# Clamped Newton factor in the QR iteration, and run-time selection of the two fallback paths (QR redo and extra angle halvings)

A Trainium2 kernel in raw Bass, reviewed for correctness before it was run.

## The reference

~~~python
import numpy as np
import jax
import jax.numpy as jnp
def _softmax(x, axis=-1):
    return jax.nn.softmax(x, axis=axis)
def _gelu(x):
    return jax.nn.gelu(x, approximate=True)
def _silu(x):
    return jax.nn.silu(x)
def _sigmoid(x):
    return jax.nn.sigmoid(x)
def _layernorm(x, axis=-1, eps=1e-05):
    m = jnp.mean(x, axis=axis, keepdims=True)
    v = jnp.var(x, axis=axis, keepdims=True)
    return (x - m) / jnp.sqrt(v + eps)
def _scatter_add(tgt, idx, src, axis=0):
    return tgt.at[idx].add(src)
def _segment_sum(src, seg, n):
    return jax.ops.segment_sum(src, seg, n)
kernel_name = 'mk_cond_seq_d1_seqx_r4_7ba63e'
def setup_inputs(seed: int=0):
    np.random.seed(seed)
    _w = jnp.asarray
    def _rec_inputs():
        import jax
        import jax.numpy as jnp
        _rk = jax.random.key(seed)
        x = -0.0003482 + 1 * jax.random.normal(jax.random.fold_in(_rk, 1), (32, 256, 288), jnp.float32)
        _lenS = 256 - jax.random.randint(jax.random.fold_in(_rk, 7), (32,), 0, max(1, 256 // 4) + 1, jnp.int32)
        _lenS2 = 256 - jax.random.randint(jax.random.fold_in(_rk, 8), (32,), 0, max(1, 256 // 4) + 1, jnp.int32)
        cond_1152 = 0.00257642 + 1.0011 * jax.random.normal(jax.random.fold_in(_rk, 11), (32, 288), jnp.float32)
        return (x, cond_1152)
    x, cond_1152 = _rec_inputs()
    def _L0_cond_setup():
        import jax, jax.numpy as jnp
        import numpy as np
        from jax.scipy.linalg import expm
        N, D, COND_DIM = (288, 64, 288)
        B, T = (16, 256)
        def _rotation(cond, W, b):
            v = jax.nn.silu(cond) @ W.T + b
            iu, ju = jnp.triu_indices(D, k=1)
            A = jnp.zeros((cond.shape[0], D, D), dtype=v.dtype)
            A = A.at[:, iu, ju].set(v).at[:, ju, iu].set(-v)
            return expm(A)
        key = jax.random.key(seed)
        k1, k2, k3, k4, k5 = jax.random.split(key, 5)
        x = jax.random.normal(k1, (B, T, N), dtype=jnp.float32)
        cond = jax.random.normal(k2, (B, COND_DIM), dtype=jnp.float32)
        P = jax.random.normal(k3, (N, D), dtype=jnp.float32)
        n_skew = D * (D - 1) // 2
        bound = 1.0 / np.sqrt(COND_DIM)
        W = jax.random.uniform(k4, (n_skew, COND_DIM), minval=-bound, maxval=bound, dtype=jnp.float32)
        b = jax.random.uniform(k5, (n_skew,), minval=-bound, maxval=bound, dtype=jnp.float32)
        return {'x': x, 'cond': cond, 'P': P, 'W': W, 'b': b}
    _L0_cond_all = _L0_cond_setup()
    _L0_cond_in = {k: v for k, v in _L0_cond_all.items() if k in ('P', 'W', 'b')}
    del _L0_cond_all
    return {'x': x, 'cond_1152': cond_1152, 'L0_cond_P': _L0_cond_in['P'], 'L0_cond_W': _L0_cond_in['W'], 'L0_cond_b': _L0_cond_in['b']}
def reference(x, cond_1152, L0_cond_P, L0_cond_W, L0_cond_b):
    import jax
    import jax.numpy as jnp
    def _L0_cond_ref(x, cond, P, W, b):
        import jax, jax.numpy as jnp
        import numpy as np
        from jax.scipy.linalg import expm
        N, D, COND_DIM = (288, 64, 288)
        B, T = (16, 256)
        def _rotation(cond, W, b):
            v = jax.nn.silu(cond) @ W.T + b
            iu, ju = jnp.triu_indices(D, k=1)
            A = jnp.zeros((cond.shape[0], D, D), dtype=v.dtype)
            A = A.at[:, iu, ju].set(v).at[:, ju, iu].set(-v)
            return expm(A)
        U, _ = jnp.linalg.qr(P)
        R = _rotation(cond, W, b)
        z = jnp.einsum('btn,nd->btd', x, U)
        z_rot = jnp.einsum('btd,bde->bte', z, R)
        x_rot = x + jnp.einsum('btd,nd->btn', z_rot - z, U)
        return x_rot
    x = _L0_cond_ref(x, cond_1152, L0_cond_P, L0_cond_W, L0_cond_b)
    return x
_drawn_inputs = setup_inputs
def setup_inputs(seed=0):
    import zlib
    import numpy as np
    out = dict(_drawn_inputs(seed))
    spreads = {}
    factors = {}
    for name, (base, spread) in spreads.items():
        noise = np.random.default_rng([zlib.crc32(name.encode()), seed]).standard_normal(out[name].shape)
        drawn = base * np.exp(spread * noise) if base else spread * noise
        out[name] = jnp.asarray(drawn.astype(out[name].dtype))
    for name, factor in factors.items():
        out[name] = (out[name] * factor).astype(out[name].dtype)
    return out
~~~

## The kernel before

This version passed the check below.

Parts that the change does not touch are left out, as marked.

~~~python
from contextlib import ExitStack
import concourse.bass as bass
from concourse import mybir
F32 = mybir.dt.float32
F32R = mybir.dt.float32r
BF16 = mybir.dt.bfloat16
I32 = mybir.dt.int32
ALU = mybir.AluOpType
ACT = mybir.ActivationFunctionType
AX = mybir.AxisListType
NB = 32
T = 256
N = 288
D = 64
NC = 3
KC = N // NC
GB = 2
NG = NB // GB
BT = GB * T
NQ = NB // 2
PG = 4
NPG = NQ // PG
Q = 32
JH = Q // 2
BANK = 512
NV = 4
IDLE_START, IDLE_G, IDLE_N0, IDLE_S2, IDLE_S3 = 6, 2, 3, 2, 7
IDLE_B, IDLE_STAGE, IDLE_E, IDLE_F = 2, 4, 6, 3
LEVELS = 3
EXTRA = 10
NORM_LIMIT = 0.5
NEWTON = 6
SWEEPS = 12
GENERAL_NEWTON = 24
NEWTON_TOL = 1e-4
SIGN_MARGIN = 256.0
C2, C3, C4, C5, C6 = 0.0416666571657677, 0.00138887393400706, 2.479333172713527e-05, 2.734932968796656e-07, 1.8413557053625046e-09
S1, S2, S3, S4, S5 = 0.166666591359001, 0.008333188068671657, 0.00019832099913381806, 2.7302947877662567e-06, 2.1809401449776777e-08
def rotation_kernel(nc, xb, cond, pc, pt, wd, bd, out):
    with ExitStack() as ctx:
        def sb(name, shape, dt=F32):
            return ctx.enter_context(nc.sbuf_tensor(name, shape, dt))
        def sem(name):
            return ctx.enter_context(nc.semaphore(name))
        x = sb("x", [KC, NG, NC, BT])
        def at_room(*tensors):
            with ExitStack() as room:
                return [room.enter_context(nc.sbuf_tensor(name, shape, dt)) for name, shape, dt in tensors]
        wq, xs = at_room(("wq", [KC + 1, NC, NV, BANK], F32), ("xs", [KC, 2, NC, 2, BT], F32R))
        pair = [128, NQ, 2, D]
        bdz, zb, zz, r1, sc, bdz2 = at_room(
            ("bdz", [128, NQ, 128], F32), ("zb", pair, F32), ("zz", pair, F32),
            ("r1", pair, F32), ("sc", pair, F32), ("bdz2", [128, NQ, 128], F32))
        mid = bdz[:, :, :].rearrange("p q (k d) -> p q k d", k=2)
        flat = zz[:, :, :, :].rearrange("p q k d -> p (q k d)")
        v1, v2, tri1, tri2 = (flat[:, k:k + 512].rearrange("p (q j) -> p q j", q=NQ) for k in range(0, 2048, 512))
        fh, em, tmp, fl, ys = at_room(
            ("fh", [128, NB, 2, D], F32R), ("em", [128, NQ, D], F32), ("tmp", [KC, 2, BT], F32),
            ("fl", [128, NB, 2, D], F32R), ("ys", [128, 2, 2, BT], F32R))
        sb("room", [128, 12288])
        y = sb("y", [128, NG, BT])
        pcs = sb("pcs", [KC, NC, D])
        phl = sb("phl", [KC, NC, 2, D], F32R)
        pts = sb("pts", [D, N])
        cnd = sb("cnd", [KC, NC, NB])
        cexp = sb("cexp", [KC, NC, NB])
        silu = sb("silu", [KC + 1, NC, NB])
        ident = sb("ident", [128, 128])
        neg3 = sb("neg3", [D, D])
        pos2 = sb("pos2", [D, D])
        phi = sb("phi", [D, D])
        su = sb("su", [D, D])
        suh = sb("suh", [D, D])
# ... lines 74 to 80 left out
        tm = sb("tm", [D, D])
        mm = sb("mm", [D, 2 * D])
        junk = sb("junk", [D, 2 * D])
        small = sb("small", [D, 8])
        qq = sb("qq", [D, 2 * D])
        qh = sb("qh", [D, 1])
        cc = sb("cc", [D, 2 * D])
        cl = sb("cl", [D, 2 * D])
        ul = sb("ul", [D, 2 * D])
        ul2 = sb("ul2", [D, 2 * D])
# ... lines 91 to 93 left out
        stats = sb("stats", [D, 4])
        st1 = sb("st1", [1, 8])
        redo_qr = sb("redo_qr", [1, 1], I32)
        phij = sb("phij", [D, D])
        inact = sb("inact", [D, D])
# ... lines 99 to 114 left out
        ps = [ctx.enter_context(nc.psum_tensor(f"ps{i}", [128, 512], F32)) for i in range(8)]
# ... lines 116 to 119 left out
        LOW_DVE = [g for g in range(NG) if g % 2 == 0]
        LOW_POOL = [g for g in range(NG) if g not in LOW_DVE]
# ... lines 122 to 128 left out
        exp_done, silu_done = sem("exp_done"), sem("silu_done")
        dv = sem("dv")
        g_ps, gdiag, groot = sem("g_ps"), sem("gdiag"), sem("groot")
        qr_mm, qr_sb = sem("qr_mm"), sem("qr_sb")
        xs_used, y_sb = sem("xs_used"), sem("y_sb")
        v_mm, b_sb = sem("v_mm"), sem("b_sb")
# ... lines 135 to 140 left out
        low_act, low_sb = sem("low_act"), sem("low_sb")
        flags, more_sb = sem("flags"), sem("more_sb")
        st_mm, st_sb = sem("st_mm"), sem("st_sb")
        ex_mm = sem("ex_mm")
# ... lines 145 to 181 left out
        def _(pool):
# ... lines 183 to 190 left out
            nc.gpsimd.affine_select(out=ident[:, :], in_=ident[:, :], compare_op=ALU.not_equal, fill=1.0,
                                    base=0, pattern=[[-1, 128]], channel_multiplier=1).then_inc(masks, 1)
            def diagonal(dst, val):
                link(nc.gpsimd.memset(dst[:, :], 0.0))
                nc.gpsimd.affine_select(out=dst[:, :], in_=dst[:, :], compare_op=ALU.not_equal, fill=val,
                                        base=0, pattern=[[-1, D]], channel_multiplier=1).then_inc(masks, 1)
            def upper(dst, val):
                link(nc.gpsimd.memset(dst[:, :], val))
# ... lines 199 to 202 left out
            nc.gpsimd.affine_select(out=phi[:, :], in_=phi[:, :], compare_op=ALU.not_equal, fill=-0.5,
                                    base=0, pattern=[[-1, D]], channel_multiplier=1).then_inc(masks, 1)
            nc.gpsimd.memset(silu[KC:KC + 1, :, :], 1.0).then_inc(masks, 1)
            diagonal(pos2, 2.0)
            upper(su, 1.0).then_inc(masks, 1)
            upper(suh, 0.5).then_inc(masks, 1)
            for dst, sign in ((upm, 1), (lom, -1)):
                link(nc.gpsimd.memset(dst[:, :], 2.0 ** -LEVELS))
                for k in range(4):
                    rows = dst[k * Q:(k + 1) * Q, :]
                    link(nc.gpsimd.affine_select(out=rows, in_=rows, compare_op=ALU.is_gt, fill=0.0,
                                                 base=0, pattern=[[sign, Q]], channel_multiplier=-sign))
            link(nc.gpsimd.memset(colm[:, 0:D], 1.0))
            link(nc.gpsimd.memset(colm[:, D:2 * D], 0.0))
# ... lines 217 to 233 left out
            nc.gpsimd.memset(bdz2[:, :, :], 0.0).then_inc(bdz_clear, 1)
            for k, op in ((0, ALU.subtract), (1, ALU.add)):
                pool.wait_ge(low_act, k + 1)
                nc.gpsimd.tensor_tensor(sc[:, :, k, :], sc[:, :, k, :], zb[:, :, k, :], op).then_inc(low_sb, 1)
# ... lines 238 to 248 left out
            for k in range(NG):
                if k + 3 in LOW_POOL:
                    y_low_pool(k + 3)
                pool.wait_ge(o_act, k + 1)
                nc.gpsimd.tensor_tensor(x[:, k, 2, :], x[:, k, 2, :], tmp[:, k % 2, :], ALU.add).then_inc(o_pool, 1)
        def f_twice(k, times=2):
            return pe_[k][:, :].rearrange("p (b a d) -> p b a d", b=8, a=1).to_broadcast([128, 8, times, D])
# ... lines 256 to 326 left out
                if g >= 2:
                    act.wait_ge(w_mm, g - 1)
                nc.scalar.activation(ys[:, g % 2, 0, :], y[:, g, :], ACT.Copy).then_inc(y_hi, 1)
            act.wait_ge(ex_mm, 4 * NPG)
            y_high(0)
            y_high(1)
            with act.Fori(0, LEVELS) as lv:
                for g in range(NPG):
                    qs = slice(g * PG, (g + 1) * PG)
                    pg = pe_[g][:, :].rearrange("p (q k d) -> p q k d", q=PG, k=2)
                    act.wait_ge(ex_dve, lv * NPG + (4 * NPG + g + 1))
                    nc.scalar.activation(bdb[D:128, qs, D:128], sc[D:128, qs, 1, :], ACT.Copy)
                    nc.scalar.activation(sc[:, qs, 0, :], pg[:, :, 1, :], ACT.Copy, scale=4.0).then_inc(ex_act, 1)
            def f_high(k):
                act.wait_ge(f_mm, k + 1)
                nc.scalar.activation(fh[:, k * 8:(k + 1) * 8, :, :], f_twice(k), ACT.Copy).then_inc(f_hi, 1)
            for k in range(4):
                f_high(k)
            for g in range(NG + 1):
                if g < NG:
                    act.wait_ge(w_mm, g + 1)
                    if g >= 2:
                        act.wait_ge(o_mm, 3 * (g - 1))
                    nc.scalar.activation(wst[:, g % 2, :], py[g % 2][:, :], ACT.Copy).then_inc(w_hi, 1)
                if g + 2 < NG:
                    y_high(g + 2)
                if g in (1, 3, 5):
                    f = (g + 1) // 2
                    act.wait_ge(f_lo, f + 1)
                    nc.scalar.activation(fl[:, f * 8:(f + 1) * 8, 1, :], fl[:, f * 8:(f + 1) * 8, 0, :].bitcast(F32), ACT.Copy).then_inc(f_dup, 1)
                if g >= 1:
                    k = g - 1
                    act.wait_ge(o_mm, 3 * k + 3)
                    if k >= 2:
                        act.wait_ge(o_pool, k - 1)
                    nc.scalar.activation(tmp[:, k % 2, :], out_banks[k % 2][2][0:KC, :], ACT.Copy).then_inc(o_act, 1)
        def newton_dve(v, mmsem, sbsem, k, active=None, check=False):
            v.wait_ge(mmsem, k + 1)
            nc.vector.tensor_copy(tm[:, :], pq[0][0:D, 0:D]).then_inc(sbsem, 1)
            v.wait_ge(mmsem, k + 2)
            if active is None:
                nc.vector.tensor_tensor(mm[:, 0:D], pq[1][0:D, 0:D], phi[:, :], ALU.mult).then_inc(sbsem, 1)
            else:
                v.wait_ge(gen_dv, active - 1)
                nc.vector.tensor_tensor(junk[:, 0:D], pq[1][0:D, 0:D], phij[:, :], ALU.mult).then_inc(gen_dv, 1)
                v.wait_ge(gen_dv, active)
                nc.vector.tensor_tensor(mm[:, 0:D], junk[:, 0:D], inact[:, :], ALU.add).then_inc(sbsem, 1)
            if check:
                nc.vector.tensor_tensor(junk[:, 0:D], pq[1][0:D, 0:D], pos2[:, :], ALU.add).then_inc(gdiag, 1)
            v.wait_ge(mmsem, k + 3)
            nc.vector.tensor_copy(xx[:, :], pq[0][0:D, 0:2 * D]).then_inc(sbsem, 1)
        def newton_pe(pe, mmsem, sbsem, k, filler=None):
            f = filler or (lambda: None)
            pe.wait_ge(sbsem, k)
            nc.tensor.matmul(pq[0][:, 0:D], gs[:, :], xx[:, 0:D], start=True, stop=True).then_inc(mmsem, 1)
            nc.tensor.matmul(pq[1][:, 0:D], ident[0:D, :], neg3[:, :], start=True, stop=False)
            f()
            pe.wait_ge(sbsem, k + 1)
            nc.tensor.matmul(pq[1][:, 0:D], xx[:, :], tm[:, :], start=False, stop=True).then_inc(mmsem, 1)
            f()
            pe.wait_ge(sbsem, k + 2)
            nc.tensor.matmul(pq[0][:, D:2 * D], mm[:, :], xx[:, D:2 * D], start=True, stop=True)
            nc.tensor.matmul(pq[0][0:D, 0:D], xx[:, D:2 * D], mm[:, 0:D], start=True, stop=True).then_inc(mmsem, 1)
            f()
        def q1_pe(mmsem):
            nc.tensor.matmul(pq[1][0:D, 0:D], pts[:, 0:D], xx[:, 0:D], start=True, stop=True)
            nc.tensor.matmul(pq[1][0:D, D:2 * D], xx[:, 0:D], pts[:, 0:D], start=True, stop=True).then_inc(mmsem, 1)
        def q1_dve(v, mmsem, k, sbsem, dvsem, base):
            v.wait_ge(mmsem, k)
            nc.vector.tensor_copy(qq[:, :], pq[1][0:D, 0:2 * D]).then_inc(dvsem, 1)
            v.wait_ge(dvsem, base + 1)
            nc.vector.tensor_tensor_reduce(out=junk[:, 0:D], in0=qq[:, 0:D], in1=ident[0:D, 0:D], scale=0.5, scalar=-0.5,
                                           op0=ALU.mult, op1=ALU.add, accum_out=qh[:, 0:1]).then_inc(dvsem, 1)
            v.wait_ge(dvsem, base + 2)
            nc.vector.memset(ul[:, :], 0.0).then_inc(sbsem, 1)
        def sweep_pe(pe, mmsem, sbsem, k):
            pe.wait_ge(sbsem, k)
            nc.tensor.matmul(pq[0][:, D:2 * D], ul[:, :], ul[:, D:2 * D], start=True, stop=True)
            nc.tensor.matmul(pq[0][0:D, 0:D], ul[:, D:2 * D], ul[:, 0:D], start=True, stop=True).then_inc(mmsem, 1)
        def x_low(v, g, r):
            v.wait_ge(x_hi, g * 3 + 3)
            src = x[:, g, 2, :] if isinstance(g, int) else x[:, bass.ds(g, 1), 2, :].rearrange("p a t -> p (a t)")
            nc.vector.tensor_tensor(xs[:, r, 2, 1, :], src, xs[:, r, 2, 0, :].bitcast(F32), ALU.subtract).then_inc(x_lo_dve, 1)
        SWEEP_DV = 5
        def sweep_dve(v, mmsem, k, sbsem, dvsem, base, dst):
            v.wait_ge(mmsem, k)
            nc.vector.tensor_tensor_reduce(out=junk[:, 0:D], in0=pq[0][0:D, 0:D], in1=ident[0:D, 0:D],
                                           scale=-0.5, scalar=qh[:, 0:1], op0=ALU.mult, op1=ALU.add,
                                           accum_out=hp[:, 0:1]).then_inc(dvsem, 1)
            nc.vector.tensor_tensor(cc[:, :], qq[:, :], pq[0][0:D, 0:2 * D], ALU.subtract).then_inc(dvsem, 1)
            v.wait_ge(dvsem, base + 1)
            nc.vector.scalar_tensor_tensor(out=uh[:, :], in0=hp[:, :], scalar=-0.5, in1=hp[:, :],
                                           op0=ALU.is_ge, op1=ALU.add).then_inc(dvsem, 1)
            v.wait_ge(dvsem, base + 2)
            nc.vector.tensor_scalar(cl[:, :], cc[:, :], 4.0, -4.0, ALU.min, ALU.max).then_inc(dvsem, 1)
            v.wait_ge(dvsem, base + 3)
            nc.vector.reciprocal(ur[:, :], uh[:, :]).then_inc(dvsem, 1)
            v.wait_ge(dvsem, base + 4)
            nc.vector.tensor_tensor(dst[:, 0:D], cl[:, 0:D], su[:, :], ALU.mult)
            v.wait_ge(dvsem, base + 5)
            nc.vector.scalar_tensor_tensor(out=dst[:, D:2 * D], in0=cl[:, D:2 * D], scalar=ur[:, 0:1],
                                           in1=suh[:, :], op0=ALU.mult, op1=ALU.mult).then_inc(sbsem, 1)
        GEN_STEPS = D * GENERAL_NEWTON
        GEN_X = 3 * GEN_STEPS + 1
        def general_dve(v):
            for h in range(2):
                last = nc.vector.tensor_scalar(xx[:, h * D:(h + 1) * D], ident[0:D, 0:D], small[:, 2:3], None, ALU.mult)
            last.then_inc(gen_sb, 1)
            with v.Fori(0, D) as j:
                per = GENERAL_NEWTON + 3
                upto = colm[:, bass.ds(D - 1 - j, D)]
                nc.vector.tensor_tensor(phij[:, :], phi[:, :], upto, ALU.mult).then_inc(gen_dv, 1)
                nc.vector.tensor_tensor(junk[:, 0:D], ident[0:D, 0:D], upto, ALU.mult).then_inc(gen_dv, 1)
                v.wait_ge(gen_dv, j * per + 2)
                nc.vector.tensor_tensor(inact[:, :], ident[0:D, 0:D], junk[:, 0:D], ALU.subtract).then_inc(gen_dv, 1)
                with v.Fori(0, GENERAL_NEWTON) as i:
                    newton_dve(v, gen_mm, gen_sb, j * (3 * GENERAL_NEWTON) + i * 3, active=j * per + (i + 4))
            base = D * (GENERAL_NEWTON + 3)
            q1_dve(v, gen_mm, GEN_X, gen_sb, gen_dv, base)
            with v.Fori(0, D) as i:
                sweep_dve(v, gen_mm, i + (GEN_X + 1), gen_sb, gen_dv, i * SWEEP_DV + (base + 2), ul)
        def general_pe(pe):
            with pe.Fori(0, GEN_STEPS) as n:
                newton_pe(pe, gen_mm, gen_sb, n * 3 + 1)
            pe.wait_ge(gen_sb, GEN_X)
            q1_pe(gen_mm)
            with pe.Fori(0, D) as i:
                sweep_pe(pe, gen_mm, gen_sb, i + (GEN_X + 1))
        @block.vector
        def _(v):
            count = [0]
            def out_(ins):
                ins.then_inc(dv, 1)
                count[0] += 1
                return count[0]
            def start_x():
                for h in range(2):
                    last = nc.vector.tensor_scalar(xx[:, h * D:(h + 1) * D], ident[0:D, 0:D], small[:, 2:3], None, ALU.mult)
                return last
            v.wait_ge(masks, 1)
            v.wait_ge(g_ps, 1)
            nc.vector.tensor_tensor_reduce(out=junk[:, 0:D], in0=pq[0][0:D, 0:D], in1=ident[0:D, 0:D],
                                           scale=1.0, scalar=0.0, op0=ALU.mult, op1=ALU.add,
                                           accum_out=small[:, 0:1]).then_inc(gdiag, 1)
            for h in range(2):
                nc.vector.tensor_copy(gs[:, h * D:(h + 1) * D], pq[0][0:D, 0:D])
            v.wait_ge(groot, 1)
            v.wait_ge(dv, out_(nc.vector.reciprocal(small[:, 2:3], small[:, 1:2])))
            start_x().then_inc(qr_sb, 1)
            v.wait_ge(p_hi, 1)
            nc.vector.tensor_tensor(phl[:, :, 1, :], pcs[:, :, :], phl[:, :, 0, :].bitcast(F32), ALU.subtract).then_inc(p_lo, 1)
            v.wait_ge(exp_done, 1)
            v.wait_ge(dv, out_(nc.vector.tensor_scalar(cexp[:, :, :], cexp[:, :, :], 1.0, None, ALU.add)))
            v.wait_ge(dv, out_(nc.vector.reciprocal(cexp[:, :, :], cexp[:, :, :])))
            nc.vector.tensor_tensor(silu[0:KC, :, :], cnd[:, :, :], cexp[:, :, :], ALU.mult).then_inc(silu_done, 1)
            def v_out(n):
                r, j0 = n // 2, n % 2 * JH
                v.wait_ge(v_mm, n + 1)
                nc.vector.transpose(vt[:, r, :, j0:j0 + JH].rearrange("p b j -> p j b"),
                                    pe_[n][0:NB, :].rearrange("p (j i) -> p j i", j=JH)).then_inc(vt_sb, 1)
            v.wait_ge(masks, 4)
            with v.Fori(0, NEWTON // 2 - 1) as i:
                for r in range(2):
                    newton_dve(v, qr_mm, qr_sb, i * 6 + 3 * r)
                    x_low(v, i * 2 + r, r)
            v.wait_ge(masks, 7)
            newton_dve(v, qr_mm, qr_sb, 3 * (NEWTON - 2))
            x_low(v, NEWTON - 2, 0)
            newton_dve(v, qr_mm, qr_sb, 3 * (NEWTON - 1), check=True)
            x_low(v, NEWTON - 1, 1)
            v_out(0)
            v.wait_ge(gdiag, 2)
            nc.vector.tensor_reduce(stats[:, 0:1], junk[:, 0:D], AX.X, ALU.max, apply_absolute_value=True)
            k = 3 * NEWTON + 1
            q1_dve(v, qr_mm, k, qr_sb, dv, count[0])
            count[0] += 2
            def mirror():
                v.wait_ge(v1_sb, 4)
                nc.vector.transpose(v2[:, :, :].rearrange("p q j -> p (q j)"), v1[:, :, :].rearrange("p q j -> p (q j)")).then_inc(v2_sb, 1)
            def triangles():
                v.wait_ge(v2_sb, 1)
                for dst, src, mask in ((tri1, v1, upm), (tri2, v2, lom)):
                    out_(nc.vector.tensor_tensor(dst, src, mask[:, :].rearrange("p (a j) -> p a j", a=1).to_broadcast([128, NQ, Q]), ALU.mult))
                tri_count.append(count[0])
            def upper_blocks():
                v.wait_ge(dv, tri_count[0])
                for h in range(2):
                    rows = slice(h * D, h * D + Q)
                    nc.vector.tensor_tensor(zb[rows, :, 1, 0:Q], tri1[rows, :, :], tri2[rows, :, :], ALU.subtract).then_inc(b_sb, 1)
            def lower_blocks():
                v.wait_ge(tri_pool, 2)
                for h in range(2):
                    rows, other = slice(h * D, h * D + Q), slice(h * D + Q, (h + 1) * D)
                    nc.vector.tensor_tensor(zb[other, :, 1, Q:D], tri3[rows, :, :], tri4[rows, :, :], ALU.subtract).then_inc(b_sb, 1)
            tri_count = []
            behind = {1: lambda: v_out(1), 4: lambda: v_out(2), 7: lambda: v_out(3), 8: mirror, 9: triangles, 10: upper_blocks}
            for i in range(SWEEPS):
                sweep_dve(v, qr_mm, k + 1 + i, qr_sb, dv, count[0], ul)
                count[0] += SWEEP_DV
                if NEWTON + i < NG:
                    x_low(v, NEWTON + i, i % 2)
                if i in behind:
                    behind[i]()
            k += SWEEPS + 1
            sweep_dve(v, qr_mm, k, qr_sb, dv, count[0], ul2)
            count[0] += SWEEP_DV
            lower_blocks()
            v.wait_ge(b_sb, 8)
# ... lines 535 to 537 left out
            for h in range(2):
                last = out_(nc.vector.tensor_reduce(vss[:, h * NQ:(h + 1) * NQ], py[h][:, :].rearrange("p (q j) -> p q j", q=NQ),
                                                    AX.X, ALU.add))
            v.wait_ge(dv, last)
            v.wait_ge(dv, out_(nc.vector.tensor_reduce(cnt[:, :], vss[:, :], AX.X, ALU.max)))
            nc.vector.tensor_scalar(more[0:1, 0:1], cnt[0:1, :], NORM_LIMIT ** 2, None, ALU.is_gt).then_inc(more_sb, 1)
            v.wait_ge(dv, out_(nc.vector.tensor_scalar(fac[:, :], cnt[:, :], NORM_LIMIT ** 2, 2.0 ** -EXTRA - 1.0, ALU.is_gt, ALU.mult)))
            v.wait_ge(dv, out_(nc.vector.tensor_scalar(fac[:, :], fac[:, :], 1.0, None, ALU.add)))
            nc.vector.scalar_tensor_tensor(out=nfac2[:, :], in0=fac[:, :], scalar=-1.0, in1=fac[:, :], op0=ALU.mult, op1=ALU.mult).then_inc(fac_sb, 1)
            v.wait_ge(qr_sb, k + 1)
            v.wait_ge(dv, out_(nc.vector.tensor_tensor(junk[:, :], ul[:, :], ul2[:, :], ALU.subtract)))
            v.wait_ge(dv, out_(nc.vector.tensor_scalar(small[:, 4:5], hp[:, :], 2.0, 1.0, ALU.mult, ALU.add)))
            v.wait_ge(dv, out_(nc.vector.tensor_reduce(small[:, 5:6], junk[:, :], AX.X, ALU.max, apply_absolute_value=True)))
            v.wait_ge(dv, out_(nc.vector.tensor_scalar(stats[:, 1:2], small[:, 5:6], SIGN_MARGIN, None, ALU.mult)))
            nc.vector.tensor_reduce(stats[:, 2:3], small[:, 4:5], AX.X, ALU.max, apply_absolute_value=True, negate=True).then_inc(st_sb, 1)
            v.wait_ge(bdz_clear, 2)
            v.wait_ge(fac_sb, 1)
            for g in range(NPG):
                v.wait_ge(ex_act, g + 1)
                nc.vector.tensor_scalar(bdz[0:D, g * PG:(g + 1) * PG, 0:D], pe_[g][0:D, 0:PG * D].rearrange("p (q d) -> p q d", q=PG),
                                        nfac2[0:D, 0:1], None, ALU.mult).then_inc(ex_dve, 1)
            for g in range(NPG):
                qs = slice(g * PG, (g + 1) * PG)
                v.wait_ge(ex_act, NPG + g + 1)
                nc.vector.tensor_copy(bdz2[0:D, qs, 0:D], zz[0:D, qs, 0, :])
                for k, ratio in ((0, C6 / C5), (1, S5 / S4)):
                    last = nc.vector.scalar_tensor_tensor(out=r1[:, qs, k, :], in0=zz[:, qs, k, :], scalar=ratio, in1=zb[:, qs, k, :],
                                                          op0=ALU.mult, op1=ALU.add)
                last.then_inc(ex_dve, 1)
            v.wait_ge(ex_mm, 2 * NPG)
            for k, ratio in ((0, C4 / C3), (1, S3 / S2)):
                last = out_(nc.vector.scalar_tensor_tensor(out=mid[:, :, k, :], in0=zz[:, :, k, :], scalar=ratio, in1=zb[:, :, k, :],
                                                           op0=ALU.mult, op1=ALU.add))
            v.wait_ge(dv, last)
            for g in range(NPG):
                qs = slice(g * PG, (g + 1) * PG)
                pg = pe_[g][:, :].rearrange("p (q k d) -> p q k d", q=PG, k=2)
                v.wait_ge(ex_mm, 2 * NPG + g + 1)
                for k, factor in ((0, C5 / C3), (1, S4 / S2)):
                    last = nc.vector.scalar_tensor_tensor(out=r1[:, qs, k, :], in0=pg[:, :, k, :], scalar=factor,
                                                          in1=mid[:, qs, k, :], op0=ALU.mult, op1=ALU.add)
                last.then_inc(ex_dve, 1)
            v.wait_ge(low_sb, 2)
            for g in range(NPG):
                qs = slice(g * PG, (g + 1) * PG)
                pg = pe_[g][:, :].rearrange("p (q k d) -> p q k d", q=PG, k=2)
                v.wait_ge(ex_mm, 3 * NPG + g + 1)
                for k, factor in ((0, -2 * C3), (1, S2)):
                    last = nc.vector.scalar_tensor_tensor(out=sc[:, qs, k, :], in0=pg[:, :, k, :], scalar=factor,
                                                          in1=sc[:, qs, k, :], op0=ALU.mult, op1=ALU.add)
                last.then_inc(ex_dve, 1)
            def y_low(g):
                v.wait_ge(y_hi, g + 1)
                nc.vector.tensor_tensor(ys[:, g % 2, 1, :], y[:, g, :], ys[:, g % 2, 0, :].bitcast(F32), ALU.subtract).then_inc(y_lo_dve, 1)
            def double(lv):
                for g in range(NPG):
                    qs = slice(g * PG, (g + 1) * PG)
                    pg = pe_[g][:, :].rearrange("p (q k d) -> p q k d", q=PG, k=2)
                    v.wait_ge(ex_mm, lv * NPG + (4 * NPG + g + 1))
                    nc.vector.scalar_tensor_tensor(out=sc[:, qs, 1, :], in0=sc[:, qs, 1, :], scalar=2.0, in1=pg[:, :, 0, :],
                                                   op0=ALU.mult, op1=ALU.add).then_inc(ex_dve, 1)
            double(0)
            v.wait_ge(st_mm, 1)
            v.wait_ge(dv, out_(nc.vector.tensor_reduce(st1[0:1, 0:3], pq[1][0:1, 0:3 * D].rearrange("p (k d) -> p k d", k=3), AX.X, ALU.max)))
            v.wait_ge(dv, out_(nc.vector.tensor_tensor(st1[0:1, 3:4], st1[0:1, 1:2], st1[0:1, 2:3], ALU.add)))
            v.wait_ge(dv, out_(nc.vector.tensor_scalar(st1[0:1, 4:5], st1[0:1, 3:4], 0.0, None, ALU.is_le)))
            v.wait_ge(dv, out_(nc.vector.scalar_tensor_tensor(out=st1[0:1, 5:6], in0=st1[0:1, 0:1], scalar=NEWTON_TOL,
                                                              in1=st1[0:1, 4:5], op0=ALU.is_le, op1=ALU.mult)))
            nc.vector.memset(redo_qr[0:1, 0:1], 1).then_inc(flags, 1)
            v.wait_ge(more_sb, 1)
            deeper = v.value_load(more[0:1, 0:1], min_val=0, max_val=1)
            double(1)
            y_low(0)
            v.wait_ge(flags, 1)
            redo = v.value_load(redo_qr[0:1, 0:1], min_val=0, max_val=1)
            with v.If(redo):
                general_dve(v)
            for h in range(2):
                last = nc.vector.tensor_copy(xd[:, h, :], xx[:, 0:D])
            last.then_inc(final, 1)
            nc.vector.tensor_scalar(sg[0:D, :], uh[:, :], 0.0, -2.0, ALU.is_ge, ALU.mult).then_inc(final, 1)
            nc.vector.tensor_scalar(sg[D:128, :], uh[:, :], 0.0, -2.0, ALU.is_ge, ALU.mult).then_inc(final, 1)
            v.wait_ge(final, 3)
            nc.vector.tensor_scalar(sg[:, :], sg[:, :], 1.0, None, ALU.add).then_inc(final, 1)
            v.wait_ge(final, 4)
            for h in range(2):
                for k in range(2):
                    nc.vector.tensor_scalar(bdx[h * D:(h + 1) * D, k * D:(k + 1) * D], xx[:, D:2 * D], sg[0:D, 0:1], None,
                                            ALU.mult).then_inc(final, 1)
            for lv in range(2, LEVELS):
                double(lv)
            v.wait_ge(uu_mm, 1)
            nc.vector.tensor_scalar(uuh[:, :], pq[1][:, 0:N], sg[:, 0:1], None, ALU.mult).then_inc(uu_sb, 1)
            v.wait_ge(uu_sb, 1)
            nc.vector.scalar_tensor_tensor(out=uul[:, :], in0=pq[1][:, 0:N], scalar=sg[:, 0:1], in1=uuh[:, :].bitcast(F32),
                                           op0=ALU.mult, op1=ALU.subtract).then_inc(uu_sb, 1)
            v.wait_ge(ex_act, (3 + LEVELS) * NPG)
            v.wait_ge(ex_pool, (1 + LEVELS) * NPG)
            v.wait_ge(ex_dve, (4 + LEVELS) * NPG)
            with v.If(deeper):
                with v.Fori(0, EXTRA) as lv:
                    for g in range(NPG):
                        qs = slice(g * PG, (g + 1) * PG)
                        pg = pe_[g][:, :].rearrange("p (q k d) -> p q k d", q=PG, k=2)
                        v.wait_ge(xtra_mm, lv * NPG + (g + 1))
                        nc.vector.scalar_tensor_tensor(out=sc[:, qs, 1, :], in0=sc[:, qs, 1, :], scalar=2.0, in1=pg[:, :, 0, :],
                                                       op0=ALU.mult, op1=ALU.add).then_inc(xtra_sb, 1)
                        nc.vector.tensor_scalar(sc[:, qs, 0, :], pg[:, :, 1, :], 4.0, None, ALU.mult)
                        v.wait_ge(xtra_sb, lv * (2 * NPG) + (2 * g + 1))
                        for h in range(2):
# ... lines 648 to 651 left out
            for k in range(2):
                qs = slice(k * 8, (k + 1) * 8)
                nc.vector.scalar_tensor_tensor(out=em[:, qs, :], in0=sc[:, qs, 0, :], scalar=-0.5, in1=sc[:, qs, 1, :],
                                               op0=ALU.mult, op1=ALU.add).then_inc(em_sb, 1)
            def f_low(k):
                v.wait_ge(f_hi, k + 1)
# ... lines 658 to 662 left out
            for g in range(NG + 1):
# ... lines 664 to 667 left out
                if g >= 1:
                    for c in range(2):
                        v.wait_ge(o_mm, 3 * (g - 1) + c + 1)
                        nc.vector.tensor_tensor(x[:, g - 1, c, :], out_banks[(g - 1) % 2][c][0:KC, :], x[:, g - 1, c, :],
                                                ALU.add).then_inc(o_dve, 1)
                if g + 2 in LOW_DVE:
                    y_low(g + 2)
        @block.tensor
        def _(pe):
            def keep_clock(n, bank=pe_[3]):
                for _ in range(n):
                    nc.tensor.matmul(bank[:, :], idle[:, 0:128], idle[:, :], start=True, stop=True)
            pe.wait_ge(idle_ones, 1)
            keep_clock(IDLE_START)
# ... lines 682 to 711 left out
            keep_clock(IDLE_G)
            newton_pe(pe, qr_mm, qr_sb, 1, lambda: keep_clock(IDLE_N0))
            pe.wait_ge(p_lo, 1)
            pe.wait_ge(silu_done, 1)
            pe.wait_ge(b_in, 16)
            for j in range(2):
                newton_pe(pe, qr_mm, qr_sb, 4 + 3 * j, block_fill(j, j))
                v_product(j)
            for j in range(3):
                newton_pe(pe, qr_mm, qr_sb, 10 + 3 * j, block_fill(2 + j, j % 2))
                v_product(j + 2)
            pe.wait_ge(pt_in, 16)
            k = 3 * NEWTON + 1
            pe.wait_ge(qr_sb, k)
            q1_pe(qr_mm)
            for j in range(SWEEPS):
                sweep_pe(pe, qr_mm, qr_sb, k + 1 + j)
                if j + NEWTON - 1 < NG:
                    for c in range(NC):
                        y_chunk(j + NEWTON - 1, (j + NEWTON - 1) % 2, c)
                if j + NEWTON - 1 < NC * NV:
                    v_product(j + NEWTON - 1)
                else:
                    pe.wait_ge(vt_sb, 1)
                    keep_clock(IDLE_S2 if j + NEWTON - 1 < NG else IDLE_S3, pe_[0])
            k += SWEEPS + 1
            sweep_pe(pe, qr_mm, qr_sb, k)
            keep_clock(IDLE_S3, pe_[0])
            pe.wait_ge(vsq_done, 1)
            pe.wait_ge(y_sb, NG)
            for h in range(2):
                last = nc.tensor.matmul(py[h][:, :], onesm[h * D:(h + 1) * D, :], vsq[h * D:(h + 1) * D, :], start=True, stop=True)
            last.then_inc(vss_mm, 1)
            def products(g, left, right, done):
                for q in range(PG):
                    p = g * PG + q
                    last = nc.tensor.matmul(pe_[g][:, q * 2 * D:(q + 1) * 2 * D], left[:, p, :],
                                            right[:, p, :, :].rearrange("p k d -> p (k d)"), start=True, stop=True)
                last.then_inc(done, 1)
            keep_clock(IDLE_B, pe_[0])
            pe.wait_ge(bd0, 2)
            for g in range(NPG):
                for q in range(PG):
                    last = nc.tensor.matmul(pe_[g][:, q * D:(q + 1) * D], bdb[:, g * PG + q, :], zb[:, g * PG + q, 1, :],
                                            start=True, stop=True)
                last.then_inc(ex_mm, 1)
            pe.wait_ge(st_sb, 1)
# ... lines 759 to 785 left out
            deeper = pe.value_load(more[0:1, 0:1], min_val=0, max_val=1)
            pe.wait_ge(flags, 1)
            redo = pe.value_load(redo_qr[0:1, 0:1], min_val=0, max_val=1)
            with pe.If(redo):
# ... lines 790 to 793 left out
            nc.tensor.matmul(pq[1][:, 0:N], xd[:, :, :].rearrange("p k d -> p (k d)"), pts[:, :],
                             start=True, stop=True).then_inc(uu_mm, 1)
            pe.wait_ge(ex_pool, NPG * (1 + LEVELS))
            pe.wait_ge(ex_act, (3 + LEVELS) * NPG)
# ... lines 798 to 804 left out
            def f_products(k):
                h, q0 = k // 2, k % 2 * 8
                nc.tensor.matmul(pe_[k][:, :], bdx[h * D:(h + 1) * D, :],
                                 em[h * D:(h + 1) * D, q0:q0 + 8, :].rearrange("p q d -> p (q d)"), start=True, stop=True).then_inc(f_mm, 1)
            pe.wait_ge(final, 8)
            keep_clock(IDLE_E, pq[0])
# ... lines 811 to 851 left out
def kernel(x, cond_1152, L0_cond_P, L0_cond_W, L0_cond_b):
# ... lines 853 to 857 left out
    P = np.asarray(L0_cond_P)
# ... lines 859 to 866 left out
    W = np.asarray(L0_cond_W)
# ... lines 868 to 871 left out
    args = [nc.dram_tensor(k, a.shape, mybir.dt.from_np(a.dtype), kind="ExternalInput").ap() for k, a in arrays.items()]
    out = nc.dram_tensor("out", xb.shape, F32, kind="ExternalOutput").ap()
# ... lines 874 to 878 left out
~~~

## The change

The kernel keeps its fast path and takes the slow ones only when the data needs them. `redo_qr` is now computed from the Newton residual and the sign margin, and `NORM_LIMIT` is set to the largest norm that three halvings and the polynomials cover. Each fast Newton step also clamps its factor to ±`FACTOR_LIMIT` before the mask multiply, so a badly conditioned `P` stays bounded until the check can send it to the general path. The clamp goes through the free tile `cl` and is ordered by the vector engine's own counter `dv`.

~~~diff
--- before.py
+++ after.py
@@ -27,10 +27,11 @@
 IDLE_START, IDLE_G, IDLE_N0, IDLE_S2, IDLE_S3 = 6, 2, 3, 2, 7
 IDLE_B, IDLE_STAGE, IDLE_E, IDLE_F = 2, 4, 6, 3
 LEVELS = 3
 EXTRA = 10
-NORM_LIMIT = 0.5
+NORM_LIMIT = 21.0
 NEWTON = 6
+FACTOR_LIMIT = 16.0
 SWEEPS = 12
 GENERAL_NEWTON = 24
 NEWTON_TOL = 1e-4
 SIGN_MARGIN = 256.0
@@ -359,14 +360,16 @@
                     act.wait_ge(o_mm, 3 * k + 3)
                     if k >= 2:
                         act.wait_ge(o_pool, k - 1)
                     nc.scalar.activation(tmp[:, k % 2, :], out_banks[k % 2][2][0:KC, :], ACT.Copy).then_inc(o_act, 1)
-        def newton_dve(v, mmsem, sbsem, k, active=None, check=False):
+        def newton_dve(v, mmsem, sbsem, k, step=None, active=None, check=False):
             v.wait_ge(mmsem, k + 1)
             nc.vector.tensor_copy(tm[:, :], pq[0][0:D, 0:D]).then_inc(sbsem, 1)
             v.wait_ge(mmsem, k + 2)
             if active is None:
-                nc.vector.tensor_tensor(mm[:, 0:D], pq[1][0:D, 0:D], phi[:, :], ALU.mult).then_inc(sbsem, 1)
+                nc.vector.tensor_scalar(cl[:, 0:D], pq[1][0:D, 0:D], FACTOR_LIMIT, -FACTOR_LIMIT, ALU.min, ALU.max).then_inc(dv, 1)
+                v.wait_ge(dv, step)
+                nc.vector.tensor_tensor(mm[:, 0:D], cl[:, 0:D], phi[:, :], ALU.mult).then_inc(sbsem, 1)
             else:
                 v.wait_ge(gen_dv, active - 1)
                 nc.vector.tensor_tensor(junk[:, 0:D], pq[1][0:D, 0:D], phij[:, :], ALU.mult).then_inc(gen_dv, 1)
                 v.wait_ge(gen_dv, active)
@@ -484,16 +487,18 @@
                 v.wait_ge(v_mm, n + 1)
                 nc.vector.transpose(vt[:, r, :, j0:j0 + JH].rearrange("p b j -> p j b"),
                                     pe_[n][0:NB, :].rearrange("p (j i) -> p j i", j=JH)).then_inc(vt_sb, 1)
             v.wait_ge(masks, 4)
+            base = count[0]
             with v.Fori(0, NEWTON // 2 - 1) as i:
                 for r in range(2):
-                    newton_dve(v, qr_mm, qr_sb, i * 6 + 3 * r)
+                    newton_dve(v, qr_mm, qr_sb, i * 6 + 3 * r, step=i * 2 + (base + r + 1))
                     x_low(v, i * 2 + r, r)
+            count[0] += NEWTON
             v.wait_ge(masks, 7)
-            newton_dve(v, qr_mm, qr_sb, 3 * (NEWTON - 2))
+            newton_dve(v, qr_mm, qr_sb, 3 * (NEWTON - 2), step=count[0] - 1)
             x_low(v, NEWTON - 2, 0)
-            newton_dve(v, qr_mm, qr_sb, 3 * (NEWTON - 1), check=True)
+            newton_dve(v, qr_mm, qr_sb, 3 * (NEWTON - 1), step=count[0], check=True)
             x_low(v, NEWTON - 1, 1)
             v_out(0)
             v.wait_ge(gdiag, 2)
             nc.vector.tensor_reduce(stats[:, 0:1], junk[:, 0:D], AX.X, ALU.max, apply_absolute_value=True)
@@ -602,9 +607,9 @@
             v.wait_ge(dv, out_(nc.vector.tensor_tensor(st1[0:1, 3:4], st1[0:1, 1:2], st1[0:1, 2:3], ALU.add)))
             v.wait_ge(dv, out_(nc.vector.tensor_scalar(st1[0:1, 4:5], st1[0:1, 3:4], 0.0, None, ALU.is_le)))
             v.wait_ge(dv, out_(nc.vector.scalar_tensor_tensor(out=st1[0:1, 5:6], in0=st1[0:1, 0:1], scalar=NEWTON_TOL,
                                                               in1=st1[0:1, 4:5], op0=ALU.is_le, op1=ALU.mult)))
-            nc.vector.memset(redo_qr[0:1, 0:1], 1).then_inc(flags, 1)
+            nc.vector.tensor_scalar(redo_qr[0:1, 0:1], st1[0:1, 5:6], -1.0, 1.0, ALU.mult, ALU.add).then_inc(flags, 1)
             v.wait_ge(more_sb, 1)
             deeper = v.value_load(more[0:1, 0:1], min_val=0, max_val=1)
             double(1)
             y_low(0)
~~~

## The check

The check is the build for the chip, then a run in the instruction-level simulator with its race detector on. The run must end, and the outputs must be finite and agree with the reference within bounds. The ways it can end:

A. it passes
B. a data race: two accesses to the same memory (SBUF, PSUM or DRAM) that nothing orders, a PSUM bank conflict among them
C. a semaphore race: a wait that different increments can meet, or an increment or clear that is not ordered with a wait and can change what the wait sees
D. deadlock or hang: instructions wait on each other for ever, whether the build finds the cycle, the simulator stops, or the run times out
E. NaN or inf turns up in an output or on the way
F. wrong values: finite, but they differ from the reference by more than the check allows
G. a read of memory that was never written or still holds another tile's data, or an access out of bounds
H. the build refuses the kernel: no space, an operand or instruction that the hardware rules do not allow, or a check of the builder such as low-precision accumulation
I. the chip stops the program with an error

## The review, before the run

**Count of `dv`.** Three `out_` calls precede the Newton loop: the reciprocal of `small` and two on `cexp`. So `base` is 3.
- The loop makes two trips of two steps. `i * 2 + (base + r + 1)` gives 4, 5, 6, 7, and each clamp increments `dv` once.
- `count[0] += NEWTON` makes 9, and the last two steps wait for `count[0] - 1` = 8 and for 9.
- `q1_dve` then starts from base 9 and waits for 10 and 11. Sweeps, `tri_count` and later waits all derive from `count[0]`.
- Every increment of `dv` in view is issued by VectorE, and none is outstanding when a clamp issues. No other increment can satisfy these waits.

**Buffer `cl`.** It is a tensor of its own, outside the shared room.
- Read after write is closed by `v.wait_ge(dv, step)`.
- For reuse, the multiply that reads `cl` increments `sbsem`. TensorE waits for that (`pe.wait_ge(sbsem, k + 2)`), then increments `mmsem`, and the vector waits for `mmsem, k + 3` before the next step. The first sweep's write of `cl` comes after that chain.

**PSUM bank `pq[1]`.** The clamp is now the reader, and its completion is reported only to `dv`. The multiply that increments `sbsem` issues after the wait on `dv`, so TensorE's next write to `pq[1]` is still ordered behind the read. The `check=True` read keeps its old place, before the `xx` copy that releases TensorE.

**Calls and operands.** `step` is inserted before `active`, but the general path passes `active=` by keyword and never needs `step`. The min/max `tensor_scalar` with two immediates is already used on `cc`. An fp32 PSUM source with an SBUF destination is legal for VectorE. Loop-register waits of this form already exist in `sweep_dve`.

**Redo flag.** `st1[0:1, 5:6]` is complete through `v.wait_ge(dv, out_(...))`. It is 0 or 1, so `-x + 1` is exact when written to I32. The vector and TensorE both wait on `flags` before loading it, so they take the same branch.

**Branches not taken.** In the code shown, the `gen_*` and `xtra_*` semaphores are waited on only inside the branches.
- Without the redo, `xx` holds the sixth Newton step and `uh` holds the last sweep. TensorE's `uu_mm` write to `pq[1]` follows `flags`, which follows the `st1` reads.
- Without the extra levels, `em` is still protected by the waits on `ex_act`, `ex_pool` and `ex_dve` that stand before `v.If(deeper)`. `fl` overlaps `sc`, but it is written after `em` has read `sc`.

**Numerics of the clamp.** The start is diagonal scaling, so XᵀGX has unit diagonal and off-diagonals near 1/√288 ≈ 0.06. The factor XᵀGX − 3I therefore stays within a few units, and ±16 does not bind on this data.

**Numerics of the redo test.** If the fifth residual is at most 1e-4, the sixth step brings it to about fp32 level. If it is not, or the sign margin fails, the general path runs, and the previous version passed with that path.

**Numerics of the exponential.** Entries of v have variance about 0.12, and there are 2016 of them. The sum of squares is about 240, perhaps 340 for the largest of 32 items, against 21² = 441.
- That sum is Σθ² over the rotation angles, so 21 bounds θ, and θ/8 ≤ 2.625.
- The gaps of C6 and S5 from the Taylor values fit a minimax range of about that size. The largest actual angles are near 5.5, or 0.7 after three halvings.
- If the limit were exceeded, the extra-level path runs, and the previous version passed with it.

**Least trusted place.** The skip of both `If` bodies deserves the least trust. The earlier passing version forced both, so any ordering that came only from the work inside them would now be missing. No such edge was found in the visible code, but parts of the TensorE stream are not shown.

Chances: A 0.86, B 0.03, C 0.01, D 0.02, E 0.01, F 0.04, G 0.01, H 0.02, I 0.00.

Forecast: A

## The result

The version passed the check.

## Which parts matter

Each of these was run through the same check:

- the change without its part at lines 368 to 368 (from `nc.vector.tensor_tensor(mm[:, 0:D], pq[1][0:D, 0:D], phi[:, :], ALU.mu`) of the kernel before: deadlocked ("DeadlockException: Deadlock detected! / simulate(): machine quiescent with 25 timeline(s) still parked — deadlock: /   core 0 I-1587: parked on DeviceAcquire { device: Engine { engine: PE, component: WAIT_STAGE }, role: OTHER, parts: DeviceParts { mask: 65535, mode: 0 } }")
- the change without its part at lines 606 to 606 (from `nc.vector.memset(redo_qr[0:1, 0:1], 1).then_inc(flags, 1)`) of the kernel before: passed the check

## Why

**The counter `dv`.** The largest risk is six new increments on a counter that many later waits share.
- Three `out_` calls come before the loop, so `base` is 3. The step `i * 2 + (base + r + 1)` gives 4 and 5 on trip 0, and 6 and 7 on trip 1.
- `count[0] += NEWTON` makes 9, so the last two Newton steps wait for 8 and 9. `q1_dve` then waits for 10 and 11.
- Each clamp increments `dv` once before its own wait.

The run without the clamp hunk shows how strict this is. There the old multiply is back, but `count[0] += NEWTON` stays.
- VectorE issues the `qq` copy in `q1_dve`, which brings `dv` to 4. It then stops at `v.wait_ge(dvsem, base + 1)`, which asks for 10. Every later increment of `dv` in view lies behind that wait in VectorE's own stream.
- TensorE has passed `q1_pe` and stands at the first `sweep_pe`, which waits for `qr_sb` 20. The start and the Newton steps give 1 + 18 = 19. The twentieth is the `ul` memset, behind VectorE's wait.
- So TensorE waits for VectorE, and VectorE waits for increments that are never issued. The tool's parked PE agrees with this count. It does not say which line I-1587 is.

The opposite slip would be leaving out `count[0] += NEWTON` and keeping the clamps. By count, `q1_dve` would wait for 4 and 5 with `dv` already at 9, and the read of `qq` would be unordered. This was not run.

**The general path keeps off `dv`.** The clamp sits in the `active is None` arm, and `general_dve` passes `active=`. The value of `dv` after the `If` is therefore the same whichever way `redo` falls.

**`cl` and `pq[1]`.** `v.wait_ge(dv, step)` orders the clamp's write of `cl` before the multiply reads it. The increment of `sbsem` stays on the multiply, which issues after that wait. TensorE's wait on `sbsem` therefore covers the clamp's read of `pq[1]` too. Had the increment moved to the clamp, TensorE could have read `mm` before it was written (not run).

**The flags.** `st1[0:1, 5:6]` is complete before the `tensor_scalar` reads it. Its values 0 and 1 map exactly to 1 and 0 in `redo_qr`. Both engines load `redo_qr` after `flags`. `more` reads partition 0 of `cnt` and `fac` reads every partition, both against `NORM_LIMIT ** 2`. The branch and the scaling agree if all partitions of `cnt` hold the same value; that rests on the contents of `onesm`, which are set in lines left out.

**What the runs decide.** The run that kept the constant `memset(redo_qr[0:1, 0:1], 1)` also passed. So the clamp's ordering and the new limit hold with the redo forced. There `general_dve` rewrites `xx`, so the clamped values do not reach the output. The full change passed with the computed flag.

**What is not settled.** No output prints `redo_qr` or `more`, so the runs do not show which branches the passing version took. An estimated sum of squares near 240 against 441 suggests that the extra levels are skipped, but the scale of `vsq` is set in lines left out. The one clamp-free version shown to pass is the kernel before, which forces the redo, so the runs leave open whether ±16 ever matters. The check's data does not exercise a badly conditioned `P`.

## On a chip

The Trainium skill's page "ScalarE: Activation LUTs" says that the shipped activation functions are approximations within set error bounds. The lines that fill `small[:, 1:2]` before `groot` are left out; if they use such a function, the residual and sign tests on a chip might land on the other side of their limits and choose another branch. Nothing shown compares the two. The new read of `cl` has a semaphore wait in front of it, which is one of the remedies that the Trainium skill's page "VectorE: DVE Perf Modes" lists for a read after a write on that engine. No chip run is shown.

## The review in hindsight

The forecast was right. What decided it was working the counter out in numbers: `base` 3, steps 4 to 9, then 10 and 11 in `q1_dve`. The run without the clamp hunk agrees with that count: with the six increments gone, the later waits are not met. The review also saw that the increment of `sbsem` stays behind the wait on `dv`, which keeps `pq[1]` safe.

One step was firmer than its support: comparing that sum with 21². For a skew matrix the sum of squares of v does equal Σθ², but the code that fills `vsq` is left out, so it was an inference that `cnt` holds this sum. It did no harm, because the review also treated the case where the extra levels run. Its least trusted place, the skip of both `If` bodies, was a fair choice. The pass raised no fault there, though no output shows which bodies were skipped.

## What to carry to other kernels

When an instruction that increments a shared counter goes into a loop, recount every later wait on that counter. The run that kept the counted total but dropped the increments deadlocked. Where one PSUM reader becomes two chained instructions, check that the semaphore which releases the bank is still raised only after the read has finished. When a forced flag becomes a computed one, a pass alone does not show which branch ran, so review both.
